# A change to a kernel

A Trainium2 kernel in raw Bass. Each change is traced through the code before it is run; then its result is given, and at the end why.

## The inputs

From the reference program:

~~~python
kernel_name = 'mk_hybrid_d1_jaxref_r4_a2e620'
~~~

The reference program's inputs, by name, type and shape:

~~~text
L0_attn_a_x: float32 [32, 512, 256]
L0_attn_a_causal_mask: bool [1, 1, 512, 512]
L0_attn_a_W_qkv: float32 [256, 768]
L0_attn_a_W_out: float32 [256, 256]
L0_attn_b_Wq: float32 [256, 256]
L0_attn_b_Wk: float32 [64, 256]
L0_attn_b_Wv: float32 [64, 256]
L0_attn_b_Wo: float32 [256, 256]
L0_attn_b_q_gain: float32 [16]
L0_attn_b_pair_mix: float32 [8, 2, 2]
L0_ffn_W1: float32 [1024, 256]
L0_ffn_b1: float32 [1024]
L0_ffn_W2: float32 [256, 1024]
L0_ffn_b2: float32 [256]
~~~

## The kernel

This version passes the check below. Parts that the changes do not touch are left out, as marked.

~~~python
from contextlib import ExitStack
import numpy as np
import concourse.bass as bass
from concourse import mybir
ALU = mybir.AluOpType
ACT = mybir.ActivationFunctionType
X = mybir.AxisListType.X
F32 = mybir.dt.float32
F32R = mybir.dt.float32r
BF16 = mybir.dt.bfloat16
P = 128
NSEQ, S, D = 32, 512, 256
NT = S // P
KB = D // P
H, HD = 16, 16
HB = H // KB
HV = HD + 1
VW = 2 * HD
FF = 4 * D
FB = FF // P
# ... lines 21 to 31 left out
UPS, DOWNS = 5, 4
ROOT_GUESS = 0x5F3759DF
SAFE_SCORE = 40.0
_WIDTHS = dict(ident=P, causal=P, heads=HB * HV, parity=2, qodd=P, qfirst=P,
# ... lines 36 to 41 left out
def constants():
# ... lines 43 to 48 left out
    head = np.repeat(np.arange(HB), HV)[None, :]
# ... lines 50 to 64 left out
def build(nc, x, w_qkv, w_out, w_b, wo_b, gain, mix, w1, b1, w2, b2, const, out):
    with ExitStack() as ctx:
        def sb(name, shape, dt=F32):
            return ctx.enter_context(nc.sbuf_tensor(name, shape, dt))
        def sem(name):
            return ctx.enter_context(nc.semaphore(name))
# ... lines 71 to 82 left out
        w1t = sb("w1t", [P, KB, FF], F32R)
        w2t = sb("w2t", [P, FB, D], F32R)
        b1c = sb("b1c", [P, FB])
# ... lines 86 to 96 left out
        class Norm:
            def __init__(self, n):
# ... lines 99 to 112 left out
                self.lo = sem(n + "lo_ready")
        at, ff = Norm("at_"), Norm("ff_")
        f_r = sb("f_r", [P, 2, S])
        f_hh = sb("f_hh", [P, 2, S], F32R)
# ... lines 117 to 126 left out
        a_state = sb("a_state", [P, NT - 1, KB, HB, VW])
# ... lines 128 to 150 left out
        Q = [ctx.enter_context(nc.psum_tensor(f"Q{n}", [P, S], F32)) for n in range(4)]
        HID = [ctx.enter_context(nc.psum_tensor(f"HID{n}", [P, S], F32)) for n in range(2)]
        Y = [ctx.enter_context(nc.psum_tensor(f"Y{n}", [P, S], F32)) for n in range(2)]
        st_a = a_s[:, 0].rearrange("p a n -> p (a n)")
        st_b = a_s[:, 1].rearrange("p a n -> p (a n)")
        st_wo, mixed = (st_b[:, n * 2 * D:(n + 1) * 2 * D].rearrange("p (o n) -> p o n", o=2) for n in range(2))
        st_wb = st_b[:, 4 * D:4 * D + KB * NB]
        st_ffn = ((x2[:].rearrange("p t d -> p (t d)"), x3[:].rearrange("p t d -> p (t d)")),
                  (ff.xn[:].rearrange("p t d -> p (t d)"), f_r[:].rearrange("p b n -> p (b n)")))
        loaded_first, loaded, setup, rounded, abs_sums, setup_pe, thr_set, quantised, prepared, ones_set = (sem(n) for n in (
            "qkv_weights_loaded", "weights_loaded", "setup_steps", "weights_rounded", "abs_row_sums", "abs_sum_ready", "thresholds_ready",
            "quantise_steps", "weights_prepared", "constants_set"))
        pool_gate, dve_gate = sem("pool_gate"), sem("dve_gate")
# ... lines 164 to 176 stand in the diff
             "rotated", "sine_products", "cosine_products", "qk_normed", "stack_hi", "stack_lo", "qk_transposed", "qk_evacuated",
             "scores_for_max", "max_ready", "scores_even_groups", "scores_odd_groups", "exp_ready", "numerators",
             "numerators_evacuated", "numerators_turned", "denominators", "normalised",
# ... lines 180 to 185 stand in the diff
            return HID[(t, t + 1, t)[j] % 2]
        QK_ORDER = (2, 3, 0, 1)
        def table(name, t, lo, hi):
            return C[name].rearrange("p (t d) -> p t d", t=NT)[:, t, lo:hi].unsqueeze(1).broadcast_to([P, H + KVH, hi - lo])
        block = ctx.enter_context(nc.Block())
        N_LOADS = 10
        N_PREPARED = 9
# ... lines 193 to 221 left out
        def _(sp):
# ... lines 223 to 226 left out
            def load(a):
                if needed(a * NT):
                    sp.wait_ge(a_out, a * NT)
                src = x[a] if isinstance(a, int) else x[bass.ds(a, 1)].rearrange("o s d -> (o s) d")
                sp.dma_start(x0[:], src.rearrange("(t p) d -> p t d", p=P)).then_inc(x_in, 16)
# ... lines 232 to 234 left out
            for half in range(2):
                sp.dma_start(st_ffn[1][half].rearrange("p (k n) -> p k n", k=FB // 2),
# ... lines 237 to 242 left out
            sp.dma_start(b1c[:], b1).then_inc(loaded, 16)
# ... lines 244 to 266 left out
        def _(pe):
            pe.wait_ge(ones_set, 5)
            def sum_rows():
                pe.wait_ge(abs_sums, 4)
                for half in range(2):
                    mm = pe.matmul(Y[0][:, 0:2], ones_f[:], gsum[:, half::2], start=(half == 0), stop=(half == 1))
                mm.then_inc(setup_pe, 1)
            def three(dst, lhs, rhs, n, start=True, last=True, loose=False):
                mm = None
                for k in range(n):
                    (lh, ll), (rh, rl) = lhs(k), rhs(k)
                    for j, (a, b) in enumerate(((lh, rh), (lh, rl), (ll, rh))):
                        mm = pe.matmul(dst, a, b, start=(start and k == 0 and j == 0), stop=(last and k == n - 1 and j == 2),
                                       skip_group_check=loose)
                return mm
            def norm_half(n, turn, hf, bank):
                pe.wait_ge(n.normed, turn * NT + 2 * hf + 2)
                for k in range(KB):
                    for t in range(2):
                        mm = pe.transpose(bank[:, k * D + t * P:k * D + (t + 1) * P],
                                          n.xn[:, 2 * hf + t, k * P:(k + 1) * P], ident)
                mm.then_inc(n.turned, 1)
            def norm_transpose(n, turn, banks):
                for hf in range(2):
                    norm_half(n, turn, hf, banks[hf])
            def at_half(turn, hf, own, carry, b=None):
# ... lines 293 to 296 left out
                if hf:
                    pe.wait_ge(at.lo, turn * 2 + 1)
                elif own is not None:
                    pe.wait_ge(f_act, own * FB + 3)
                else:
                    pe.wait_ge(f_act, (carry + 1) * FB)
                norm_half(at, turn, hf, HID[0])
            def f_norm(turn):
# ... lines 305 to 325 stand in the diff
                pe.wait_ge(f_lo, turn * FB + fb + 1)
                if fb == 0:
                    if needed(turn * 2):
                        pe.wait_ge(f_out, turn * 2)
                    for j, y in enumerate(Y):
                        rows = slice(2 * BR * j, 2 * BR * j + 2 * BR)
                        pe.matmul(y[:], share[rows, :], b2r[rows].rearrange("p t n -> p (t n)"), start=True, stop=False,
                                  skip_group_check=True)
                for t in tiles:
                    for j, h in enumerate((f_hh, f_hl)):
                        mm = pe.matmul(Y[t // 2][:, (t % 2) * D:(t % 2 + 1) * D], h[:, fb % 2, t * P:(t + 1) * P],
                                       w2t[:, fb, :], start=False, stop=(fb == FB - 1 and j == 1), skip_group_check=True)
                if NT - 1 in tiles:
                    mm.then_inc(f_w2, 1)
            def f_unit(turn, k):
                if turn is not None:
                    if k + 1 < FB:
                        f_up(turn, k + 1)
# ... lines 344 to 347 left out
            def alone(own, carry, last):
                for k in range(FB - DOWNS):
                    carried(carry, k)
                if own is not None:
                    f_norm(own)
                    for k in range(-1, FB if last else DOWNS):
# ... lines 354 to 358 left out
            def norm_for_a(s):
                pe.wait_ge(a_sm, (s.a + 1) * 16)
                norm_transpose(at, first_turn(s.next_a), Q)
            def qk(a, j, b_done=None):
# ... lines 363 to 365 left out
                if j == 0:
                    pe.wait_ge(at.lo, first_turn(a) * 2 + 2)
                    if b_done is not None:
                        pe.wait_ge(b_ex, (b_done + 1) * 2 * NBL)
                if j >= 2:
                    pe.wait_ge(a_rq_s, a * 4 + j - 1)
                three(Q[j % 2][:], lambda k: (wqkv_h[:, k, m * P:(m + 1) * P], wqkv_l[:, k, m * P:(m + 1) * P]),
                      lambda k: (at.xh[:, k, :], at.xl[:, k, :]), KB).then_inc(a_qk, 1)
            def qkv(b, t, a_done):
                if b is None:
                    return
                if t == 0:
                    pe.wait_ge(at.lo, second_turn(b) * 2 + 2)
                    pe.wait_ge(a_sm, a_done * 16)
                if t >= 2:
                    pe.wait_ge(b_v_s, b * NT + t - 1)
                three(Q[t % 2][:, 0:NB],
                      lambda k: (at.xh[:, k, t * P:(t + 1) * P], at.xl[:, k, t * P:(t + 1) * P]),
                      lambda k: (wb_h[:, k, :], wb_l[:, k, :]), KB).then_inc(b_qkv, 1)
            def program(guarded):
                def phase1(s):
                    a, n, own, carry = s.a, first_turn(s.a), second_turn(s.c), first_turn(s.b)
# ... lines 388 to 394 stand in the diff
                        if own is not None:
                            f_norm(own)
                    def next_norm(half):
                        at_half(turn_b, half, own, carry)
                    def values(pair):
                        if pair == 0 and needed(b_done * NT):
                            pe.wait_ge(b_out, b_done * NT)
                            pe.wait_ge(b_yn, b_done * NT)
                        for half in range(2):
                            t = 2 * pair + half
                            mm = three(Q[2 + pair][:, half * D:(half + 1) * D],
# ... lines 406 to 408 left out
                        mm.then_inc(a_vp, 1)
                    def turn_keys(pair):
                        pe.wait_ge(a_v_s, a * 2 + pair + 1)
                        if pair == 0:
                            pe.wait_ge(a_ph, a * 4 + 2)
                        for ch in ((0, 1), (2,))[pair]:
                            for k in range(KB):
# ... lines 416 to 436 stand in the diff
                            pe.wait_ge(a_kt_s, (a + 1) * 2)
# ... lines 438 to 453 stand in the diff
                            if ch:
                                for j in range(4):
                                    k, e = divmod(j, 2)
                                    pe.matmul(Q[3][VW * j:VW * (j + 1), cols], a_state[:, ch - 1, k, 2 * r + e, :],
                                              a_qT[:, k, ch * P:(ch + 1) * P],
                                              start=(r == 0), stop=False, skip_group_check=True)
                            for j in range(4):
                                k, e = divmod(j, 2)
                                mm = pe.matmul(Q[3][VW * j:VW * (j + 1), cols], a_v[:, ch, k * HB + 2 * r + e, :],
                                               a_s[:, ch % 2, r, j * P:(j + 1) * P],
                                               start=(ch == 0 and r == 0), stop=True, skip_group_check=True)
                                if r == 3:
                                    mm.then_inc(a_o, 1)
                    def turn_numer(ch):
# ... lines 468 to 473 stand in the diff
                    def turn_y(ch):
                        pe.wait_ge(a_yn, a * NT + ch + 1)
                        for k in range(KB):
                            mm = pe.transpose(Q[2][:, k * P:(k + 1) * P], a_y[:, k * P:(k + 1) * P], ident)
                        mm.then_inc(a_t, 1)
                    def project(ch):
                        pe.wait_ge(a_l, a * NT + ch + 1)
                        three(Q[2][:, 0:D], lambda k: (a_yh[:, k, :], a_yl[:, k, :]),
                              lambda k: (wout_h[:, k, :], wout_l[:, k, :]), KB).then_inc(a_p, 1)
                    if a is None:
                        alone(own, carry, s.last)
                        if s.b is not None:
                            norm_for_b(s)
                            for t in range(NT):
# ... lines 488 to 536 stand in the diff
                    numer(3, 1)
                    project(2)
# ... lines 539 to 549 stand in the diff
                def phase2(s):
                    b, n, own, carry = s.b, second_turn(s.b), first_turn(s.a), second_turn(s.c)
                    a_done = NSEQ if s.a is None else s.a + 1
                    turn_a = first_turn(s.next_a)
# ... lines 554 to 559 stand in the diff
                    def own_norm():
                        if own is not None:
                            f_norm(own)
                    def next_norm(half):
                        at_half(turn_a, half, own, carry, b)
                    def turn_qk(t, j):
                        if j == 0:
                            pe.wait_ge(b_lo, b * NT + t + 1)
                        if j == 2:
                            pe.wait_ge(b_te, b * 12 + 3 * t + 1)
                        elif t == 0:
                            if j == 0:
                                pe.wait_ge(a_out, a_done * NT)
                        elif t == 1:
                            pe.wait_ge(b_te, b * 12 + 3 - j)
                        elif own is not None:
                            pe.wait_ge(f_act, own * FB + t - 1 + j)
                        else:
                            pe.wait_ge(f_act, (carry + 1) * FB)
                        if t == 3 and j == 0:
                            pe.wait_ge(b_te, b * 12 + 9)
                        src = b_ks[:, t % 2] if j == 2 else b_qs[:, t % 2, 8 * j:8 * j + 8]
                        src = src.rearrange("p h s d -> p (h s d)")
                        for r in range(2 if j == 2 else REP):
                            mm = pe.transpose(turn_bank(t, j)[:, r * P:(r + 1) * P].bitcast(F32R),
                                              src[:, r * P:(r + 1) * P], ident_r[:])
                        mm.then_inc(b_t, 1)
# ... lines 587 to 589 left out
                    def for_max(bl, g2, nk):
# ... lines 591 to 593 left out
                        for gp in range(2):
                            for rp in range(2):
                                mm = pe.matmul(dst[:, 2 * gp + rp, :],
                                               b_qT[64 * g2:64 * g2 + 64, gp, bl, rp * P:(rp + 1) * P],
                                               keys(bl, g2, gp, nk), start=False, stop=True, skip_group_check=True)
                        mm.then_inc(b_mm, 1)
# ... lines 600 to 608 left out
                    def scores(bl):
                        j = b * NBL + bl
                        if bl % 2 == 0:
                            pe.wait_ge(b_te, b * 12 + 3 * (bl // 2) + 3)
                        if bl == 0:
                            pe.wait_ge(b_v_s, (b + 1) * NT)
                        if not guarded:
                            if bl:
                                pe.wait_ge(b_ex, j * 2 - 1)
                            mask(bl, 0)
                            if bl:
                                pe.wait_ge(b_ex, j * 2)
                            mask(bl, 1)
                            for gp in range(2):
                                for g2 in range(2):
                                    mm = score(bl, g2, gp)
                                    if gp:
                                        mm.then_inc(b_s[g2], 1)
                            return
                        for g2 in range(2):
                            if bl:
                                pe.wait_ge(b_ex, j * 2 - 1 + g2)
                            for_max(bl, g2, W if bl == 0 else P)
                            pe.wait_ge(b_mx, j * 2 + g2 + 1)
                            mask(bl, g2)
                            for gp in range(2):
                                score(bl, g2, gp)
                            for u in range(4):
                                mm = pe.matmul(Q[g2][:, u * P:(u + 1) * P],
                                               b_m[:, bl % 2, 4 * g2 + u:4 * g2 + u + 1].broadcast_to([P, P]),
                                               neg_ident[:], start=False, stop=True, skip_group_check=True)
                            mm.then_inc(b_s[g2], 1)
                    def numer(bl):
                        t, e = divmod(bl, 2)
                        if e == 0:
                            if t:
                                pe.wait_ge(b_ne, b * NT + t)
                            else:
                                pe.wait_ge(b_v_s, (b + 1) * NT)
                                pe.wait_ge(b_te, b * 12 + 5)
                            if t == 1:
                                pe.wait_ge(b_vm_s, (b + 1) * 32)
                        pe.wait_ge(b_ex, (b * NBL + bl + 1) * 2)
                        v = b_v[:, t] if e or t == 0 else b_vm[:, t]
                        for g in range(KVH):
                            gp, g2 = divmod(g, 2)
                            pe.matmul(Q[3][VW * g:VW * (g + 1), e * REP * W:(e + 1) * REP * W], v[:, g, :],
                                      b_p[:, e, g2, gp * REP * W:(gp + 1) * REP * W],
                                      start=(e == 0), stop=True, skip_group_check=True).then_inc(b_o, 1)
                    def turn_numer(t):
# ... lines 659 to 663 left out
                        for i in range(2):
                            for rp in range(2):
                                mm = pe.transpose(Q[2][:, (2 * i + rp) * P:(2 * i + rp + 1) * P],
                                                  b_nT[:, 2 * rp + i], ident)
                        mm.then_inc(b_nt, 1)
                    def turn_y(t):
                        pe.wait_ge(b_yn, b * NT + t + 1)
                        for i in range(2):
                            mm = pe.transpose(Q[2][:, i * P:(i + 1) * P], b_y[:, i * P:(i + 1) * P], ident)
                        mm.then_inc(b_t2, 1)
# ... lines 674 to 677 left out
                    if b is None:
                        alone(own, carry, False)
# ... lines 680 to 683 left out
                    up(5)
                    up(6)
                    down(4)
                    up(7)
                    down(5)
# ... lines 689 to 691 left out
                    scores(0)
                    down(6)
                    scores(1)
# ... lines 695 to 697 left out
                    down(7)
                    turn_qk(1, 2)
                    numer(0)
                    numer(1)
                    scores(2)
                    up(0)
                    turn_numer(0)
                    up(1)
                    scores(3)
                    turn_y(0)
                    numer(2)
                    down(0)
                    turn_qk(2, 0)
                    numer(3)
                    turn_qk(2, 1)
                    down(1)
# ... lines 714 to 716 left out
                    scores(4)
                    turn_numer(1)
                    up(2)
                    turn_y(1)
                    scores(5)
                    numer(4)
# ... lines 723 to 725 left out
                    numer(5)
                    next_norm(0)
                    scores(6)
                    turn_numer(2)
                    up(3)
                    scores(7)
                    numer(6)
                    turn_y(2)
                    next_norm(1)
                    numer(7)
                    project(2)
                    down(2)
# ... lines 738 to 742 left out
                    up(4)
                    down(3)
# ... lines 745 to 751 left out
        def _(act):
# ... lines 753 to 759 left out
                act.activation(wob_h[:], mixed, ACT.Copy).then_inc(rounded, 1)
            def norm_hi(n, turn, banks, halves=range(2)):
                for hf in halves:
                    act.wait_ge(n.turned, turn * 2 + hf + 1)
                    act.activation(n.xh[:, :, hf * D:(hf + 1) * D],
                                   banks[hf][:, :].rearrange("p (k n) -> p k n", k=KB), ACT.Copy).then_inc(n.hi, 1)
            def f_norm(turn):
# ... lines 767 to 779 stand in the diff
                        f_relu(carry, k)
                if own is not None:
                    f_norm(own)
                    for k in range(FB if last else UPS):
                        f_relu(own, k)
            def norm_for_b(s, banks, halves=range(2)):
                done = NSEQ if s.a is None else s.a + 1
                act.wait_ge(a_qk, done * 4)
                act.wait_ge(a_vp, done * 2)
                norm_hi(at, second_turn(s.b), banks, halves)
            def norm_for_a(s, banks, halves=range(2)):
                if s.b is not None:
                    act.wait_ge(b_qkv, (s.b + 1) * NT)
                else:
                    act.wait_ge(a_qk, (s.a + 1) * 4)
                    act.wait_ge(a_vp, (s.a + 1) * 2)
                norm_hi(at, first_turn(s.next_a), banks, halves)
# ... lines 797 to 804 left out
                if t == 0 and needed(b * NBL):
                    act.wait_ge(b_o, b * NBL * KVH)
                act.activation(b_v[:, t, :, 0:HD], Q[t % 2][:, QK:NB].rearrange("p (h j) -> p h j", h=KVH),
                               ACT.Copy).then_inc(b_v_s, 1)
            def program(guarded):
                def phase1(s):
                    a, own, carry = s.a, second_turn(s.c), first_turn(s.b)
# ... lines 812 to 818 stand in the diff
                    def next_norm(half):
                        if s.b is not None:
                            norm_for_b(s, AT_HID, (half,))
                    def values(pair):
                        act.wait_ge(a_vp, a * 2 + pair + 1)
                        if pair == 0 and needed(a * NT * 4):
                            act.wait_ge(a_o, a * NT * 4)
                        act.activation(a_v[:, 2 * pair:2 * pair + 2, :, 0:HD],
                                       Q[2 + pair][:, :].rearrange("p (t h j) -> p t h j", t=2, h=H), ACT.Copy).then_inc(a_v_s, 1)
                    def keys(pair):
                        act.wait_ge(a_kn, a * 2 + pair + 1)
                        if pair == 0 and needed(a * 3):
                            act.wait_ge(a_u, a * 3)
                        n = (2, 1)[pair]
                        act.activation(a_kt[:, 2 * pair:2 * pair + n, :],
                                       Q[2 + pair][:, 0:n * D].rearrange("p (t n) -> p t n", t=n), ACT.Copy).then_inc(a_kt_s, 1)
                    def qk_exp(j):
                        act.wait_ge(a_qk, a * 4 + j + 1)
                        if needed(a * 4 + j - 1):
                            act.wait_ge(a_ph, a * 4 + j - 1)
                        if j == 1 and s.b is not None:
                            act.wait_ge(b_nt, s.b * NT)
                        act.activation(a_eq[:, j % 2, :], Q[j % 2][:], ACT.Exp).then_inc(a_eq_s, 1)
                        act.activation(a_relu[:, j % 2, :], Q[j % 2][:], ACT.Relu).then_inc(a_rq_s, 1)
                    def evacuate_numer(ch):
                        act.wait_ge(a_o, (a * NT + ch + 1) * 4)
                        if needed(a * NT + ch):
                            act.wait_ge(a_nt, a * NT + ch)
                        act.activation(a_nT, Q[3][:, :].rearrange("p (r q) -> p r q", r=4), ACT.Copy).then_inc(a_ne, 1)
# ... lines 848 to 852 left out
                    if a is None:
                        alone(own, carry, s.last)
# ... lines 855 to 877 left out
                    next_norm(0)
                    y_hi(1)
                    evacuate_numer(2)
                    next_norm(1)
# ... lines 882 to 888 left out
                def phase2(s):
                    b, own, carry = s.b, first_turn(s.a), second_turn(s.c)
                    def relu(fb):
                        turn = own if fb < UPS else carry
                        if turn is not None:
                            f_relu(turn, fb)
# ... lines 895 to 897 left out
                    def next_norm(half):
                        if s.next_a is not None:
                            norm_for_a(s, AT_HID, (half,))
# ... lines 901 to 937 left out
                    if b is None:
                        alone(own, carry, False)
# ... lines 940 to 979 left out
                    next_norm(0)
# ... lines 981 to 984 left out
                    next_norm(1)
# ... lines 986 to 993 left out
        def _(dve):
# ... lines 995 to 1011 left out
            def prepare_rest():
# ... lines 1013 to 1025 left out
                for hi, lo, src in ((wout_h, wout_l, st_a[:, KB * 3 * D:KB * 4 * D].rearrange("p (k n) -> p k n", k=KB)),
                                    (wb_h, wb_l, st_wb.rearrange("p (k n) -> p k n", k=KB)), (wob_h, wob_l, mixed)):
                    dve.tensor_tensor(lo[:], src, hi[:], ALU.subtract).then_inc(prepared, 1)
# ... lines 1029 to 1037 left out
            def norm_stats(n, turn, src, tiles):
# ... lines 1039 to 1042 left out
                for t in tiles:
                    dve.bn_stats(n.st[:, t, :], src[:, t, :]).then_inc(n.bn, 1)
# ... lines 1045 to 1048 left out
            def norm_apply(n, turn, src):
# ... lines 1050 to 1052 left out
                for t in range(NT):
                    dve.tensor_scalar(n.xn[:, t, :], src[:, t, :], n.mv[:, t, 0:1], n.rstd[:, t:t + 1],
                                      ALU.subtract, ALU.mult).then_inc(n.normed, 1)
            def norm_lo(n, turn, banks, halves=range(2)):
                for hf in halves:
                    dve.wait_ge(n.hi, turn * 2 + hf + 1)
                    dve.tensor_tensor(n.xl[:, :, hf * D:(hf + 1) * D], banks[hf][:, :].rearrange("p (k n) -> p k n", k=KB),
                                      n.xh[:, :, hf * D:(hf + 1) * D], ALU.subtract).then_inc(n.lo, 1)
            def f_lo_part(turn, fb):
                if turn is not None:
                    dve.wait_ge(f_act, turn * FB + fb + 1)
                    if needed(turn * FB + fb - 1):
                        dve.wait_ge(f_w2, turn * FB + fb - 1)
                    dve.tensor_tensor(f_hl[:, fb % 2, :], f_r[:, fb % 2, :], f_hh[:, fb % 2, :], ALU.subtract).then_inc(f_lo, 1)
            def f_apply(turn, src):
                if turn is not None:
                    norm_apply(ff, turn, src)
            def f_norm_lo(turn):
                if turn is not None:
                    norm_lo(ff, turn, HID)
            def f_finish(turn, src, dst):
                if turn is not None:
                    dve.wait_ge(f_w2, (turn + 1) * FB)
                    for y in range(2):
                        dve.tensor_tensor(dst[:, 2 * y:2 * y + 2, :], Y[y][:, :].rearrange("p (t n) -> p t n", t=2),
                                          src[:, 2 * y:2 * y + 2, :], ALU.add).then_inc(f_out, 1)
# ... lines 1079 to 1092 left out
            def alone(own, src, carry, finish, stats, apply, lo, last):
                f_apply(own, src)
                for k in range(UPS, FB):
                    f_lo_part(carry, k)
                if carry is not None:
# ... lines 1098 to 1102 left out
                if own is not None:
                    for k in range(FB if last else UPS):
                        f_lo_part(own, k)
                if lo is not None:
                    lo()
            def program(guarded):
                def phase1(s):
                    a, own, carry = s.a, second_turn(s.c), first_turn(s.b)
                    turn_b = second_turn(s.b)
                    def low(fb):
                        f_lo_part(own if fb < UPS else carry, fb)
                    def own_apply():
                        f_apply(own, x3)
                    def own_norm_lo():
                        f_norm_lo(own)
# ... lines 1118 to 1120 left out
                    def next_apply():
                        if s.b is not None:
                            norm_apply(at, turn_b, x2)
                    def next_norm_lo(half):
                        if s.b is not None:
                            norm_lo(at, turn_b, AT_HID, (half,))
                    def phi(j):
                        dve.wait_ge(a_rq_s, a * 4 + j + 1)
                        if j == 0 and needed(a * NT * 4):
                            dve.wait_ge(a_o, a * NT * 4)
                        dst = (a_kT, a_qT)[j // 2][:, j % 2, :]
                        dve.scalar_tensor_tensor(out=dst, in0=a_eq[:, j % 2, :], scalar=1.0, in1=a_relu[:, j % 2, :],
                                                 op0=ALU.min, op1=ALU.add).then_inc(a_ph, 1)
                    def by_parity(m):
                        dve.wait_ge(a_ph, a * 4 + 2 + m + 1)
                        for e in range(2):
                            dve.tensor_scalar(a_qz[:, m, e, :], a_qT[:, m, :], C["parity"][:, e:e + 1], None,
                                              ALU.mult).then_inc(a_qz_s, 1)
                    def mask(ch, tiles=range(4)):
# ... lines 1140 to 1148 stand in the diff
                        if ch == 0 and needed(a * NT * 4):
# ... lines 1150 to 1156 stand in the diff
                        o = Q[2][:, :].rearrange("p (h j) -> p h j", h=H)
                        steps_before = a * 2 * NT + 2 * ch
                        dve.wait_ge(a_nt, a * NT + ch + 1)
                        dve.tensor_scalar(a_den[:, 0, :], o[:, :, HD], A_EPS, None, ALU.add).then_inc(a_dn, 1)
                        dve.wait_ge(a_dn, steps_before + 1)
                        dve.reciprocal(a_den[:, 1, :], a_den[:, 0, :]).then_inc(a_dn, 1)
                        dve.wait_ge(a_dn, steps_before + 2)
                        if needed(a * NT + ch):
# ... lines 1165 to 1171 left out
                    def residual(ch):
                        dve.wait_ge(a_p, a * NT + ch + 1)
                        if ch == 0 and carry is not None:
                            dve.wait_ge(f_out, (carry + 1) * 2)
                        dve.tensor_tensor(x1[:, ch, :], Q[2][:, 0:D], x0[:, ch, :], ALU.add).then_inc(a_out, 1)
                    def f1_stats(ch):
                        dve.wait_ge(a_out, a * NT + ch + 1)
                        norm_stats(ff, first_turn(a), x1, [ch])
                    if a is None:
# ... lines 1181 to 1183 left out
                        else:
                            alone(own, x3, carry, lambda: finish_first(s), lambda: stats_for_b(s),
                                  lambda: norm_apply(at, turn_b, x2), lambda: norm_lo(at, turn_b, Q), False)
                        return
                    low(5)
                    phi(0)
                    low(6)
                    phi(1)
                    own_apply()
                    phi(2)
                    phi(3)
                    by_parity(0)
# ... lines 1196 to 1206 stand in the diff
                    normalise(0)
                    mask(1, (2, 3))
                    low(0)
                    y_lo(0)
                    next_apply()
                    low(1)
                    residual(0)
# ... lines 1214 to 1235 left out
                def phase2(s):
                    b, own, carry = s.b, first_turn(s.a), second_turn(s.c)
                    turn_a = first_turn(s.next_a)
                    def low(fb):
                        f_lo_part(own if fb < UPS else carry, fb)
                    def own_apply():
                        f_apply(own, x1)
                    def own_norm_lo():
                        f_norm_lo(own)
# ... lines 1245 to 1343 left out
                    def f2_stats(t):
                        dve.wait_ge(b_out, b * NT + t + 1)
                        norm_stats(ff, second_turn(b), x3, [t])
# ... lines 1347 to 1373 left out
                    own_norm_lo()
# ... lines 1375 to 1427 left out
        def _(pool):
# ... lines 1429 to 1431 left out
            pool.memset(a_v[:, :, :, HD:HV], 1.0)
            pool.memset(a_v[:, :, :, HV:VW], 0.0)
            pool.memset(a_state[:, :, :, :, HV:VW], 0.0).then_inc(ones_set, 1)
            pool.memset(b_v[:, :, :, HD:HV], 1.0)
            pool.memset(b_v[:, :, :, HV:VW], 0.0).then_inc(ones_set, 1)
            def quantise():
                pool.wait_ge(thr_set, 1)
                for j, dst in enumerate((w1t, w2t)):
                    flat = dst[:].rearrange("p k n -> p (k n)")
                    for half in range(2):
                        src, part, n = st_ffn[j][half], flat[:, half * 1024:(half + 1) * 1024], 3 * (2 * j + half)
                        pool.sem_inc(pool_gate)
                        pool.tensor_scalar(part, src, thr[:, j:j + 1], None, ALU.is_gt).then_inc(quantised, 1)
                        pool.wait_ge(quantised, n + 1)
                        pool.sem_inc(pool_gate)
                        pool.tensor_scalar(src, src, thr[:, 2 + j:3 + j], None, ALU.is_lt).then_inc(quantised, 1)
                        pool.wait_ge(quantised, n + 2)
                        pool.tensor_tensor(part, part, src, ALU.subtract).then_inc(quantised, 1)
            def root(tmp, chain, start, dst, ready):
# ... lines 1451 to 1461 left out
                last = pool.tensor_tensor(dst, y, u, ALU.mult)
# ... lines 1463 to 1470 left out
            def program(guarded):
# ... lines 1472 to 1476 left out
                def phase2(s):
# ... lines 1478 to 1487 left out
                    def own_rstd():
                        if s.a is not None:
                            norm_rstd(ff, first_turn(s.a))
# ... lines 1491 to 1493 left out
                    def second_rstd():
                        norm_rstd(ff, second_turn(b))
# ... lines 1496 to 1510 left out
def arrays_of(x, W_qkv, W_out, Wq, Wk, Wv, Wo, q_gain, pair_mix, W1, b1, W2, b2):
    wq = Wq.T.reshape(D, 2, 2, REP, HD).transpose(0, 1, 3, 2, 4).reshape(D, D)
    return {
# ... lines 1514 to 1521 left out
        "b1": b1.reshape(FB, P).T,
# ... lines 1523 to 1540 left out
~~~

## The check

Each version is built for the chip and then run in the instruction-level simulator with its race detector on. The run must end, and the outputs must be finite and agree with the reference within bounds. A version can fail by a data race, a semaphore race, a deadlock, NaN or inf, wrong values, a read of memory that it has not written, or a refusal by the build. The simulator fills memory that was never written with NaN and refuses most reads of bytes that still belong to an earlier tile.

## Change 1, to the kernel above

~~~diff
--- before.py
+++ after.py
@@ -164,13 +164,13 @@
         x_in, stored = sem("x_loaded"), sem("x_stored")
         f_h, f_rr, f_act, f_lo, f_w2, f_out = (sem(n) for n in (
             "f_hidden_ready", "f_relu_ready", "f_hi_ready", "f_lo_ready", "f_down_done", "f_added"))
-        (a_vp, a_v_s, a_kn, a_kt_s, a_qk, a_eq_s, a_rq_s, a_ph, a_qz_s, a_sc0, a_sc1, a_sm, a_u, a_st, a_o, a_ne, a_nt, a_dn,
+        (a_vp, a_v_s, a_kn, a_kt_s, a_qk, a_eq_s, a_rq_s, a_ph, a_qz_s, a_sc0, a_sc1, a_sc2, a_sc3, a_sm, a_u, a_st, a_o, a_ne, a_nt, a_dn,
          a_yn, a_t, a_h, a_l, a_p, a_out) = (sem("a_" + n) for n in (
              "v_projected", "v_ready", "k_turned", "k_ready", "qk_projected", "q_exp", "q_relu",
-             "phi_ready", "q_split_by_parity", "scores_even_rows", "scores_odd_rows", "scores_masked", "state_summed",
+             "phi_ready", "q_split_by_parity", "scores_rows_0", "scores_rows_1", "scores_rows_2", "scores_rows_3", "scores_masked", "state_summed",
              "state_ready", "numerators", "numerators_evacuated", "numerators_turned",
              "denominator_steps", "normalised", "y_transposed", "y_hi", "y_lo", "projected", "added"))
-        a_sc = (a_sc0, a_sc1)
+        a_sc = (a_sc0, a_sc1, a_sc2, a_sc3)
         (b_qkv, b_raw_s, b_sq_s, b_v_s, b_ss_s, b_ch, b_rs_s, b_vm_s, b_rot, b_ro, b_rc_s, b_qr_s, b_hi, b_lo, b_t, b_te, b_mm,
          b_mx, b_s0, b_s1, b_ex, b_o, b_ne, b_nt, b_dn, b_yn, b_t2, b_h2, b_l2, b_pp, b_out) = (sem("b_" + n) for n in (
              "projected", "raw_ready", "squares", "v_ready", "sums_of_squares", "rstd_steps", "rstd_ready", "straddling_v_ready",
@@ -180,6 +180,8 @@
              "y_transposed", "y_hi", "y_lo", "out_projected", "added"))
         b_s = (b_s0, b_s1)
         AT_HID = (HID[0], HID[0])
+        A_SCORES = (Q[3], Q[0], Q[1], HID[1])
+        ONE_HID, TWO_HID = (HID[0], HID[0]), (HID[0], HID[1])
         def turn_bank(t, j):
             if t < 2:
                 return (Q[2], Q[3], Q[2])[j]
@@ -305,21 +307,23 @@
                 if needed(turn * FB):
                     pe.wait_ge(f_act, turn * FB)
                 norm_transpose(ff, turn, HID)
-            def f_up(turn, fb, at_turn=None, blocks=range(KB)):
+            def f_up(turn, fb, at_turn=None, banks=TWO_HID):
                 if turn is None:
                     return
                 if fb == 0:
                     pe.wait_ge(ff.lo, turn * 2 + 2)
-                if fb == UPS - 1 and at_turn is not None:
+                if fb == (UPS - 2 if banks is ONE_HID else UPS - 1) and at_turn is not None:
                     pe.wait_ge(at.lo, at_turn * 2 + 2)
-                if fb >= 2:
+                if banks is ONE_HID:
+                    if fb:
+                        pe.wait_ge(f_act, turn * FB + fb)
+                elif fb >= 2:
                     pe.wait_ge(f_act, turn * FB + fb - 1)
-                for k in blocks:
+                for k in range(KB):
                     for j, src in enumerate((ff.xh, ff.xl)):
-                        mm = pe.matmul(HID[fb % 2][:], w1t[:, k, fb * P:(fb + 1) * P], src[:, k, :],
+                        mm = pe.matmul(banks[fb % 2][:], w1t[:, k, fb * P:(fb + 1) * P], src[:, k, :],
                                        start=(k == 0 and j == 0), stop=(k == KB - 1 and j == 1))
-                if KB - 1 in blocks:
-                    mm.then_inc(f_h, 1)
+                mm.then_inc(f_h, 1)
             def f_down(turn, fb, tiles=range(NT)):
                 if turn is None:
                     return
@@ -388,7 +392,7 @@
                     b_done = a - 1 if s.b is not None and a is not None else 0
                     turn_b = second_turn(s.b)
                     def up(fb):
-                        f_up(own if fb < UPS else carry, fb, turn_b)
+                        f_up(own if fb < UPS else carry, fb, turn_b, ONE_HID)
                     def down(fb):
                         f_down(own if fb < DOWNS else carry, fb)
                     def own_norm():
@@ -416,21 +420,26 @@
                                 mm = pe.transpose(Q[2 + pair][:, (ch % 2) * D + k * P:(ch % 2) * D + (k + 1) * P],
                                                   a_kT[:, k, ch * P:(ch + 1) * P], ident)
                         mm.then_inc(a_kn, 1)
-                    def scores(ch, pair):
-                        if ch == 0 and pair == 0:
+                    def scores(ch):
+                        if ch == 0:
                             pe.wait_ge(a_qz_s, (a + 1) * 4)
                             pe.wait_ge(a_ph, (a + 1) * 4)
+                            pe.wait_ge(a_kt_s, (a + 1) * 2)
+                            if own is not None:
+                                pe.wait_ge(ff.lo, own * 2 + 2)
+                            elif carry is not None:
+                                pe.wait_ge(f_act, carry * FB + UPS)
                         else:
-                            pe.wait_ge(a_sm, a * 16 + 4 * ch + 2 * pair)
+                            pe.wait_ge(a_sm, a * 16 + 4 * ch)
+                            pe.wait_ge(a_ne, a * NT + ch)
                         for k in range(KB):
-                            for n in range(2):
-                                r = 2 * pair + n
+                            for r in range(4):
                                 rows = slice(32 * r, 32 * r + 32)
-                                mm = pe.matmul(Q[n][:, k * 2 * P:(k + 1) * 2 * P].rearrange("p (e q) -> p e q", e=2),
+                                mm = pe.matmul(A_SCORES[r][:, k * 2 * P:(k + 1) * 2 * P].rearrange("p (e q) -> p e q", e=2),
                                                a_kT[rows, k, ch * P:(ch + 1) * P], a_qz[rows, k, :, ch * P:(ch + 1) * P],
                                                start=(k == 0), stop=(k == KB - 1), skip_group_check=True)
                                 if k == KB - 1:
-                                    mm.then_inc(a_sc[n], 1)
+                                    mm.then_inc(a_sc[r], 1)
                     def state(ch):
                         if ch == 0:
                             pe.wait_ge(a_v_s, (a + 1) * 2)
@@ -438,16 +447,11 @@
                         if ch:
                             pe.wait_ge(a_st, a * 3 + ch)
                         for k in range(KB):
-                            mm = pe.matmul(Q[3][:, k * HB * HV:(k + 1) * HB * HV].rearrange("p (h j) -> p h j", h=HB),
+                            mm = pe.matmul(Q[2][:, k * HB * HV:(k + 1) * HB * HV].rearrange("p (h j) -> p h j", h=HB),
                                            a_kt[:, ch, k * P:(k + 1) * P], a_v[:, ch, k * HB:(k + 1) * HB, 0:HV],
                                            start=(ch == 0 and k == 0), stop=True, skip_group_check=True)
                         mm.then_inc(a_u, 1)
                     def numer(ch, pair):
-                        if pair == 0:
-                            if ch:
-                                pe.wait_ge(a_ne, a * NT + ch)
-                            else:
-                                pe.wait_ge(a_st, (a + 1) * (NT - 1))
                         pe.wait_ge(a_sm, a * 16 + 4 * ch + 2 * pair + 2)
                         for r in (2 * pair, 2 * pair + 1):
                             cols = slice(r * P, (r + 1) * P)
@@ -468,6 +472,8 @@
                         pe.wait_ge(a_ne, a * NT + ch + 1)
                         if ch:
                             pe.wait_ge(a_out, a * NT + ch)
+                        else:
+                            pe.wait_ge(a_st, (a + 1) * (NT - 1))
                         for r in range(4):
                             mm = pe.transpose(Q[2][:, r * P:(r + 1) * P], a_nT[:, r], ident)
                         mm.then_inc(a_nt, 1)
@@ -488,49 +494,45 @@
                                 qkv(s.b, t, NSEQ)
                         return
                     up(5)
-                    up(6)
                     qk(a, 2)
                     values(0)
                     down(4)
+                    up(6)
                     values(1)
                     qk(a, 3)
+                    down(5)
                     up(7)
-                    down(5)
                     turn_keys(0)
                     down(6)
                     turn_keys(1)
                     own_norm()
                     state(0)
-                    scores(0, 0)
                     state(1)
                     down(7)
-                    scores(0, 1)
                     state(2)
+                    scores(0)
                     up(0)
-                    scores(1, 0)
                     numer(0, 0)
                     numer(0, 1)
                     up(1)
+                    scores(1)
                     turn_numer(0)
-                    scores(1, 1)
-                    up(2)
+                    down(0)
                     turn_y(0)
                     numer(1, 0)
-                    scores(2, 0)
+                    numer(1, 1)
                     project(0)
-                    numer(1, 1)
-                    down(0)
+                    up(2)
+                    scores(2)
                     turn_numer(1)
-                    scores(2, 1)
-                    next_norm(0)
+                    down(1)
                     turn_y(1)
                     numer(2, 0)
                     numer(2, 1)
                     project(1)
-                    scores(3, 0)
-                    down(1)
+                    next_norm(0)
+                    scores(3)
                     turn_numer(2)
-                    scores(3, 1)
                     next_norm(1)
                     turn_y(2)
                     numer(3, 0)
@@ -539,11 +541,11 @@
                     qkv(s.b, 0, a + 1)
                     turn_numer(3)
                     up(3)
-                    up(4)
+                    qkv(s.b, 1, a + 1)
                     turn_y(3)
                     down(2)
+                    up(4)
                     project(3)
-                    qkv(s.b, 1, a + 1)
                     qkv(s.b, 2, a + 1)
                     down(3)
                     qkv(s.b, 3, a + 1)
@@ -554,6 +556,8 @@
                     def up(fb):
                         if fb in (2, 3) and own is not None:
                             pe.wait_ge(b_te, b * 12 + 3 * fb + 3)
+                        if fb == UPS and carry is not None:
+                            pe.wait_ge(a_sm, a_done * 16)
                         f_up(own if fb < UPS else carry, fb, turn_a)
                     def down(fb):
                         f_down(own if fb < DOWNS else carry, fb)
@@ -767,13 +771,13 @@
                 if needed(turn * FB):
                     act.wait_ge(f_h, turn * FB)
                 norm_hi(ff, turn, HID)
-            def f_relu(turn, fb):
+            def f_relu(turn, fb, banks=TWO_HID):
                 act.wait_ge(f_h, turn * FB + fb + 1)
                 if needed(turn * FB + fb - 1):
                     act.wait_ge(f_lo, turn * FB + fb - 1)
                     act.wait_ge(f_w2, turn * FB + fb - 1)
-                act.activation(f_r[:, fb % 2, :], HID[fb % 2][:], ACT.Relu, bias=b1c[:, fb:fb + 1]).then_inc(f_rr, 1)
-                act.activation(f_hh[:, fb % 2, :], HID[fb % 2][:], ACT.Relu, bias=b1c[:, fb:fb + 1]).then_inc(f_act, 1)
+                act.activation(f_r[:, fb % 2, :], banks[fb % 2][:], ACT.Relu, bias=b1c[:, fb:fb + 1]).then_inc(f_rr, 1)
+                act.activation(f_hh[:, fb % 2, :], banks[fb % 2][:], ACT.Relu, bias=b1c[:, fb:fb + 1]).then_inc(f_act, 1)
             def alone(own, carry, last):
                 if carry is not None:
                     for k in range(UPS, FB):
@@ -812,7 +816,7 @@
                     def relu(fb):
                         turn = own if fb < UPS else carry
                         if turn is not None:
-                            f_relu(turn, fb)
+                            f_relu(turn, fb, ONE_HID)
                     def own_norm():
                         if own is not None:
                             f_norm(own)
@@ -1140,9 +1144,9 @@
                         if tiles[0] == 0 and needed(a * NT + ch - 1):
                             dve.wait_ge(a_o, (a * NT + ch - 1) * 4)
                         for r in tiles:
-                            dve.wait_ge(a_sc[r % 2], a * 8 + 2 * ch + r // 2 + 1)
+                            dve.wait_ge(a_sc[r], a * NT + ch + 1)
                             dve.tensor_tensor(a_s[:, ch % 2, r, :].rearrange("p (h q) -> p h q", h=4),
-                                              Q[r % 2][:, :].rearrange("p (h q) -> p h q", h=4),
+                                              A_SCORES[r][:, :].rearrange("p (h q) -> p h q", h=4),
                                               causal.unsqueeze(1).broadcast_to([P, 4, P]), ALU.mult).then_inc(a_sm, 1)
                     def state(ch):
                         dve.wait_ge(a_u, a * 3 + ch + 1)
@@ -1150,7 +1154,7 @@
                             dve.wait_ge(a_o, a * NT * 4)
                         for k in range(KB):
                             mult = dve.tensor_tensor(a_state[:, ch, k, :, 0:HV],
-                                                     Q[3][:, k * HB * HV:(k + 1) * HB * HV].rearrange("p (h j) -> p h j", h=HB),
+                                                     Q[2][:, k * HB * HV:(k + 1) * HB * HV].rearrange("p (h j) -> p h j", h=HB),
                                                      C["heads"].rearrange("p (h j) -> p h j", h=HB), ALU.mult)
                         mult.then_inc(a_st, 1)
                     def normalise(ch):
@@ -1196,11 +1200,11 @@
                     by_parity(1)
                     low(7)
                     state(0)
+                    own_norm_lo()
+                    state(1)
+                    state(2)
                     mask(0, (0, 1))
-                    state(1)
-                    own_norm_lo()
                     mask(0, (2, 3))
-                    state(2)
                     finish_first(s)
                     mask(1, (0, 1))
                     next_stats()
~~~

### Trace

1. The diff, hunk by hunk.
 - Semaphores: `a_sc0, a_sc1` become `a_sc0..a_sc3`, with four names to match.
 - New tuples: `A_SCORES = (Q[3], Q[0], Q[1], HID[1])`, `ONE_HID`, `TWO_HID`.
 - PE `f_up`: takes `banks`, drops `blocks`; `ONE_HID` waits for `f_act` at `fb`, and the `at.lo` wait moves to `fb == UPS - 2`.
 - PE phase1 `up`: passes `ONE_HID`.
 - PE `scores(ch)`: all four row groups at once, new waits on `a_kt_s`, `ff.lo` or `f_act`, and `a_ne`.
 - PE `state`: Q[3] becomes Q[2]. `numer` loses its `a_ne` and `a_st` waits; `turn_numer(0)` gains the `a_st` wait.
 - PE phase1 issue order: rewritten, including `next_norm(0)`, `down`, `up` and `qkv(s.b, 1, ...)`.
 - PE phase2 `up`: waits for `a_sm` at `fb == UPS`.
 - ACT `f_relu`: takes `banks`; phase1 passes `ONE_HID`. No other ACT line moves.
 - DVE `mask` and `state`: read the new banks and semaphores. `own_norm_lo`, `state(1)` and `state(2)` now precede `mask(0, ...)`.

2. Semaphore counts for the scores. Each `scores(ch)` raises each `a_sc[r]` once, at `k == KB - 1`, so four times per `a`. `mask` waits for `a * NT + ch + 1`: for a=0, 1 to 4; for a=1, 5 to 8; for a=31, up to 128. The name tuple also gains exactly two strings against two removed and four added. Counts agree.

3. Does Q[3] hold scores row 0 and numerators without an overlap? `scores(1)` writes Q[3] after `pe.wait_ge(a_ne, a * NT + ch)`, so numerators of chunk 0 have been evacuated by ACT. `numer(1, 0)` waits for `a_sm` at `a*16 + 6`, after tiles r=0,1 are masked, so Q[3] has been read. For chunk 0, `a_kt_s >= (a+1)*2` shows that ACT has read the keys in Q[3]. Q[0] and Q[1] are free because `a_ph >= (a+1)*4` follows the fourth `phi`, which follows both ACT reads. Closed.

4. HID[1] under scores row 3. `own_norm` writes HID[0] and HID[1]; `pe.wait_ge(ff.lo, own * 2 + 2)` follows the DVE read of both halves. Without `own`, `f_act >= carry*FB + 5` covers relu 3, the last reader of HID[1] among ups 0 to 4. Phase2 `up(5)` returns to HID[1] and waits for `a_sm` at `a_done * 16`, the last mask. Bank ownership holds.

5. HID[0] under ONE_HID. Phase1 `up(5)` waits for `f_act >= turn*8 + 5`, so relu 4 has read HID[0]. `up(6)` waits for 6, `up(7)` for 7. `up(3)` waits for `at.lo >= turn_b*2 + 2`, after both next-norm halves were read; `next_norm(0)` waits for `f_act >= own*8 + 3`, relu 2. Phase2 `up(6)` then needs 5, covering relu 4. ACT uses the same tuple on both sides; `alone` uses TWO_HID on both. Closed.

6. Q[2] under the state sums. `state(0)` follows the keys in Q[2]; its printed wait list includes `a_v_s`, and one line of it is omitted. `turn_numer(0)` rewrites Q[2] after `a_st >= (a+1)*3`, which covers the DVE reads of all three state sums. Closed as far as the printed lines go.

7. Cross-engine order at the start of phase1. PE: `up(5)`, `qk(a, 2)`, `values(0)`, `down(4)`, `up(6)`. `up(6)` needs relu 5, which needs `f_w2 >= 4` from the previous phase. `up(7)` needs relu 6, which needs `f_w2 >= 5`, from `down(4)` already issued. DVE's `low(5)` precedes `down(5)`'s need. No cycle is visible.

8. The middle: `scores(1)`, `turn_numer(0)`, `down(0)`, `turn_y(0)`. DVE runs `mask(1, (0, 1))`, then `next_stats()`, `normalise(0)`, `mask(1, (2, 3))`, `low(0)`, `y_lo(0)`. `down(0)` needs `low(0)`, whose predecessors need nothing of PE beyond `turn_numer(0)`, which is earlier on PE. No cycle here either.

9. Does the move of `next_norm(0)` agree with ACT? New PE order: `turn_y(1)`, `numer(2, 0)`, `numer(2, 1)`, `project(1)`, `next_norm(0)`, `scores(3)`. Before the change, `next_norm(0)` came ahead of `turn_y(1)`. ACT's phase1, untouched, prints four adjacent lines: `next_norm(0)`, `y_hi(1)`, `evacuate_numer(2)`, `next_norm(1)`.

10. Follow it with a=1 and b=0. PE reaches `project(1)` and halts at `pe.wait_ge(a_l, a * NT + ch + 1)`, that is `a_l >= 6`. That increment belongs to "y_lo" of chunk 1. Its body is omitted, but `project` reads `a_yh` and `a_yl` behind this single wait, so the low part must follow the high part made by ACT's `y_hi(1)`. ACT, before `y_hi(1)`, runs `norm_for_b(s, AT_HID, (0,))`, whose `norm_hi` has `act.wait_ge(n.turned, turn * 2 + hf + 1)`.

11. Who raises `at.turned` to `turn_b*2 + 1`? Only PE's `norm_half`, with `mm.then_inc(n.turned, 1)`, called from `next_norm(0)`. That call now stands behind `project(1)` in PE's own stream. Could an earlier increment serve? Each turn gives two, and the wait asks for one above all earlier turns. Could ACT pass over its wait? The Trainium skill's PSUM page states that the ScalarE queue is strict FIFO, so `y_hi(1)` stays behind it. The PE page limits reordering to LDWEIGHTS pulled ahead of matmuls, and a blocked wait in the instruction stream is not skipped.

12. The cycle: PE `project(1)` waits for `y_lo(1)`; that needs ACT `y_hi(1)`; ACT waits for `at.turned`; PE raises it only after `project(1)`. It needs `s.b is not None` (otherwise ACT's `next_norm` does nothing), which holds in every full step of the 32-sequence pipeline.

13. Remaining tail: `up(3)`, `qkv(s.b, 1, ...)`, `turn_y(3)`, `down(2)`, `up(4)`. `up(4)` needs relu 3, which needs `f_w2` from `down(1)`, already issued. Part of ACT's order there is omitted; nothing printed opposes it.

14. Weighing: bank reuse and counts hold on the printed lines. The PE order against ACT's unchanged order closes a wait cycle on every schedule in the first step having both `a` and `b`. The forecast is a hang, before any output could be compared.

Verdict before the run: it deadlocks (chance of passing: 4 in 100).

### Result

The version deadlocked.

~~~text
DeadlockException: Deadlock detected!
simulate(): machine quiescent with 25 timeline(s) still parked — deadlock:
  core 0 I-13212: parked on SemWait { wait: SyncWait { sync_type: semaphore, id: 158, ant_name: Some("a_y_hi"), wait_mode: sem_ge_imm, wait_value: Some(6), wait_reg: None }, receive_overhead_ns: 7 }
  core 0 I-15364: parked on SemWait { wait: SyncWait { sync_type: semaphore, id: 163, ant_name: Some("b_raw_ready"), wait_mode: sem_ge_imm, wait_value: Some(1), wait_reg: None }, receive_overhead_ns: 35 }
  core 0 I-5056: parked on SemWait { wait: SyncWait { sync_type: semaphore, id: 159, ant_name: Some("a_y_lo"), wait_mode: sem_ge_imm, wait_value: Some(6), wait_reg: None }, receive_overhead_ns: 29 }
[cut]
~~~

## Trying a fix

Steps 9 to 12 found it: `a_y_lo` at 6 is PE's `project(1)` for a=1, `a_y_hi` at 6 likely DVE's `y_lo(1)`; the message is cut. PE's `next_norm(0)` must precede `project(1)`; moving it there leaves ACT's order, and the DVE's left-out one, alone.

~~~diff
--- before.py
+++ after.py
@@ -527,9 +527,9 @@
                     turn_numer(1)
                     down(1)
+                    next_norm(0)
                     turn_y(1)
                     numer(2, 0)
                     numer(2, 1)
                     project(1)
-                    next_norm(0)
                     scores(3)
                     turn_numer(2)
~~~

`next_norm(0)` now raises `at.turned` before `project(1)`, so ACT can reach `y_hi(1)`. Its own wait for relu 2 follows the already issued `up(2)` and `down(0)`, and HID[0] stays untouched until `up(3)`, which waits for `at.lo`. No count changes. The remaining risk is a second cycle or race in a later step with `own` or `carry` set, since parts of the ACT and DVE orders are left out and the run stopped early. Chance of passing: 82 in 100.

The patched version passed the check.

The patched version passed in the simulator but was not run on a chip. The patch cures the cycle and keeps the new banks and semaphores. "HID[0] stays untouched until `up(3)`" is false: `AT_HID = (HID[0], HID[0])`, so `next_norm(1)` writes it first, after its own wait for `at.lo` at `turn * 2 + 1`, which shows that the first half has been read. The relu 2 wait holds only with `own`. "must precede" presumes ACT's order. Giving `a_y_hi` to `y_lo(1)` guessed at a left-out body.

## Why change 1 failed

Each engine's stream meets its waits in order, so two streams have to agree on the order of a mutual handshake. The Trainium skill's PSUM page calls the ScalarE queue strict FIFO. Before the change, PE issued `next_norm(0)` even before `turn_y(1)`, which agreed with ACT. A chip would hang too, since the waits are in the program; not run.

The trace in hindsight. The forecast of a hang was right, and steps 9 to 12 decided it. Step 10 inferred the omitted `y_lo` and `y_hi` bodies; the message's waits support that link. Step 12's "every full step of the 32-sequence pipeline" is not shown by the printed lines: ACT's `next_norm` tests only `s.b`, and the makeup of the steps is in left-out lines; the message shows the stop at a=1. Step 6 is false in "one line of it is omitted": the kernel's listing prints that line of `state`, `pe.wait_ge(a_kt_s, (a + 1) * 2)`, between the two parts that stand in the diff, and it shows that ACT has read the keys in Q[2]. Step 13 left an omitted ACT order open; the patched version, which differs from the failing one only in this call's place, settles it for the simulator.

To carry over. When a call that signals another engine is moved past a wait in one engine's stream, compare the new order with the other engine's unchanged calls, and follow what each needs before it can answer.
